# State-space scan conditioning, six-layer attention and feed-forward stack, residual add

A Trainium2 kernel in raw Bass, and a series of changes to it. Each change is traced through the code, then its result is given.

The kernel keeps the activations on chip in `res` and runs three parts in turn: `cond_block` with its `scan_phase`, then `stack`, then `add_input`. In each part every engine has its own instruction stream, and only semaphores order them; `wait_for` drops a wait whose count is a plain integer of 0 or less. The scan walks `S` = 32 steps with two slots in buffers such as `x_now`, `u` and `h`: PE projects and sums, the scalar engine copies and forms `u`, DVE updates `h`, and the Pool engine builds `cdiag`. The stack walks `NG` groups of four tiles, with the attention of group `i`, the output projection and normalisation of group `i - 1` and the feed-forward of group `i - 2` in one `body(i)`. The products of the last two all pass through the single PSUM tensor `pg`, so each write of it must follow the read of the product before.

## The inputs

The reference program's inputs, by name, type and shape:

~~~text
x: float32 [128, 32, 128]
cond_2048: float32 [128, 256]
L0_cond_W_in: float32 [512, 128]
L0_cond_W_conv: float32 [256, 1, 4]
L0_cond_b_conv: float32 [256]
L0_cond_ln_g: float32 [256]
L0_cond_ln_b: float32 [256]
L0_cond_W_xproj: float32 [48, 256]
L0_cond_W_dt: float32 [16, 16]
L0_cond_b_dt: float32 [16]
L0_cond_A_log: float32 [16]
L0_cond_D: float32 [256]
L0_cond_W_out: float32 [128, 256]
L0_ffn_Wqkv: float32 [6, 128, 3072]
L0_ffn_q_scale: float32 [6, 64]
L0_ffn_k_scale: float32 [6, 64]
L0_ffn_Wo: float32 [6, 1024, 128]
L0_ffn_ln_g: float32 [6, 128]
L0_ffn_ln_b: float32 [6, 128]
L0_ffn_W1: float32 [6, 128, 682]
L0_ffn_b1: float32 [6, 682]
L0_ffn_W2: float32 [6, 341, 128]
L0_ffn_b2: float32 [6, 128]
~~~

## The kernel

This version passes the check below. Parts that the changes do not touch are left out, as marked.

~~~python
from contextlib import ExitStack
import numpy as np
import concourse.bass as bass
from concourse import mybir
F32 = mybir.dt.float32
BF16 = mybir.dt.bfloat16
ALU = mybir.AluOpType
ACT = mybir.ActivationFunctionType
AX = mybir.AxisListType
P = 128
B, S, DM = 128, 32, 128
DI, DS, TAPS = 256, 16, 4
NPROJ = 3 * DS
DEPTH, HEADS, DH = 6, 16, 64
INNER = HEADS * DH
HID = 341
QK_SCALE = 8.0
TOKENS = B * S
TILE_B = P // S
GT = 4
GTOK = GT * P
TILES = TOKENS // P
GROUPS = TILES // GT
NG = DEPTH * GROUPS
NT = NG * GT
HP = HEADS // 2
HBLK = [(0, 128), (128, 128), (256, HID - 256)]
LN_EPS = 1e-5
NORM_SHIFT = 20
NEG = -1e30
ROT_OPS = 6
FFN_DMAS = 10
EXP_LN = "natural_log_exp_and_others"
def wait_for(eng, sem, count):
    if isinstance(count, int) and count <= 0:
        return
    eng.wait_ge(sem, count)
def cond_block(nc, d, res):
    with ExitStack() as ctx:
        def sb(name, shape, dt=F32):
            return ctx.enter_context(nc.sbuf_tensor(name, shape, dt))
        def pb(name, shape):
            return ctx.enter_context(nc.psum_tensor(name, shape, F32))
        def sem(name):
            return ctx.enter_context(nc.semaphore(name))
# ... lines 46 to 63 left out
        temb = sb("c_temb", [P, DI])
        tap_bias = sb("c_tap_bias", [P, TAPS, DI])
        tap_tmp = sb("c_tap_tmp", [P, DI])
        x_ring = sb("c_x_ring", [P, 4, DM])
        xT_ring = sb("c_xT_ring", [DM, 4, P])
        xn = sb("c_xn", [P, S, DI])
        gate = sb("c_gate", [P, S, DI])
        pre = sb("c_pre", [P, 2, DI])
        stats = sb("c_stats", [P, 2, 6])
        mv_t = sb("c_mv_t", [P, 2, 2])
        mv = sb("c_mv", [P, S, 2])
        rstd = sb("c_rstd", [P, S])
        ln_tmp = sb("c_ln_tmp", [P, S])
        sqs = sb("c_sqs", [P, DI])
        nrm = sb("c_nrm", [P, S])
        eps_c = sb("c_eps", [P, 1])
        pconv = pb("c_pconv", [P, 512])
        pgate = pb("c_pgate", [P, 512])
        ptr = pb("c_ptr", [P, 512])
# ... lines 83 to 90 left out
        x_transposed = sem("c_x_transposed")
        xT_ready = sem("c_xT_ready")
        oldest_read = sem("c_oldest_read")
        conv_done = sem("c_conv_done")
        gate_done = sem("c_gate_done")
        pre_ready = sem("c_pre_ready")
        silu_done = sem("c_silu_done")
        gate_ready = sem("c_gate_ready")
        stats_done = sem("c_stats_done")
        aggr_done = sem("c_aggr_done")
        mv_done = sem("c_mv_done")
        ln_done = sem("c_ln_done")
        rstd_ready = sem("c_rstd_ready")
        norm_chain = sem("c_norm_chain")
        sq_done = sem("c_sq_done")
        nrm_ready = sem("c_nrm_ready")
        with nc.Block() as block:
            @block.sync
            def _(sp):
# ... lines 110 to 151 left out
                def transpose_x(t, k):
                    if isinstance(t, int) and t >= S:
                        return
                    pe.wait_ge(x_loaded[k], (t // 4 + 1) * 16)
                    wait_for(pe, xT_ready, t)
                    pe.transpose(ptr[:, 0:P], x_ring[:, k, :], ident[:]).then_inc(x_transposed, 1)
                def step(t, k, more):
                    pe.wait_ge(xT_ready, t + 1)
                    wait_for(pe, pre_ready, t)
                    for tap in range(TAPS):
                        one = pe.matmul(pconv[:, 0:DI], xT_ring[:, (k + 1 + tap) % 4, :], wtap[:, tap, :],
                                        start=(tap == 0), stop=(tap == TAPS - 1))
                        if tap == 0:
                            one.then_inc(oldest_read, 1)
                    one.then_inc(conv_done, 1)
                    if more:
                        transpose_x(t + 1, (k + 1) % 4)
                    wait_for(pe, gate_ready, t)
                    pe.matmul(pgate[:, 0:DI], xT_ring[:, k, :], winT[:, 2:4, :], start=True, stop=True)\
                        .then_inc(gate_done, 1)
# ... lines 172 to 180 left out
            def _(act):
                act.wait_ge(set_up, 1)
                act.copy(winT[:].rearrange("m r p -> m (r p)"), ptr[:]).then_inc(set_up_used, 1)
                act.wait_ge(set_up, 2)
                act.copy(woutT[:].rearrange("p f m -> p (f m)"), pconv[:, 0:2 * P]).then_inc(set_up_used, 1)
                act.copy(proj_w[:, :, 0:2 * DS],
                         pconv[:, 256:256 + 2 * NPROJ].rearrange("p (f n) -> p f n", f=2)[:, :, 0:2 * DS])\
# ... lines 188 to 191 left out
                def xT_copy(t, k):
                    act.wait_ge(x_transposed, t + 1)
                    wait_for(act, oldest_read, t)
                    if not isinstance(t, int) or t >= 4:
                        wait_for(act, gate_done, t - 3)
                    act.copy(xT_ring[:, k, :], ptr[:, 0:P]).then_inc(xT_ready, 1)
                def step(t, k, more):
                    if more:
                        xT_copy(t + 1, (k + 1) % 4)
                    act.wait_ge(pre_ready, t + 1)
                    act.activation(xn[:, bass.ds(t, 1), :].rearrange("p o c -> p (o c)"), pre[:, k % 2, :], ACT.Silu)\
                        .then_inc(silu_done, 1)
                    act.wait_ge(gate_done, t + 1)
                    act.activation(gate[:, bass.ds(t, 1), :].rearrange("p o c -> p (o c)"), pgate[:, 0:DI], ACT.Silu)\
                        .then_inc(gate_ready, 1)
# ... lines 207 to 215 left out
                act.preload_act_table_set(EXP_LN)
                act.wait_ge(mv_done, S)
                act.activation(ln_tmp[:], mv[:, :, 1], ACT.Ln, bias=eps_c[:]).then_inc(ln_done, 1)
                act.wait_ge(ln_done, 1)
                act.activation(rstd[:], ln_tmp[:], ACT.Exp, scale=-0.5).then_inc(rstd_ready, 1)
# ... lines 221 to 226 left out
            def _(dve):
                dve.wait_ge(small_loaded, 8 * 16)
                dve.wait_ge(set_up_used, 1)
                for k in range(TAPS):
                    dve.tensor_tensor(wtap[:, k, :], winT[:, 0:2, :].rearrange("m r p -> m (r p)"), wconv[:, :, k],
                                      ALU.mult).then_inc(taps_ready, 1)
                done = 0
                for t in range(TAPS):
                    dve.tensor_tensor(tap_tmp[:], temb[:], wconv[:, :, TAPS - 1 - t], ALU.mult).then_inc(chain, 1)
                    done += 1
                    dve.wait_ge(chain, done)
                    dve.tensor_tensor(tap_bias[:, t, :], tap_tmp[:], bconv[:] if t == 0 else tap_bias[:, t - 1, :],
                                      ALU.add).then_inc(chain, 1)
                    done += 1
                    dve.wait_ge(chain, done)
                def statistics(t, k):
                    dve.wait_ge(silu_done, t + 1)
                    wait_for(dve, aggr_done, t - 1)
                    dve.bn_stats(stats[:, k % 2, :], xn[:, bass.ds(t, 1), :].rearrange("p o c -> p (o c)"))\
                        .then_inc(stats_done, 1)
                    dve.wait_ge(stats_done, t + 1)
                    if not isinstance(t, int) or t:
                        keep(t - 1, k - 1)
                    dve.bn_aggr(mv_t[:, k % 2, :], stats[:, k % 2, :]).then_inc(aggr_done, 1)
                def keep(t, k):
                    dve.wait_ge(aggr_done, t + 1)
                    dve.tensor_copy(mv[:, bass.ds(t, 1), :].rearrange("p o c -> p (o c)"), mv_t[:, k % 2, :])\
                        .then_inc(mv_done, 1)
                def step(t, k):
                    dve.wait_ge(conv_done, t + 1)
                    wait_for(dve, silu_done, t - 1)
                    bias = tap_bias[:, min(t, TAPS - 1) if isinstance(t, int) else TAPS - 1, :]
                    dve.tensor_tensor(pre[:, k % 2, :], pconv[:, 0:DI], bias, ALU.add).then_inc(pre_ready, 1)
                for t in range(4):
                    step(t, t)
                    if t:
                        statistics(t - 1, t - 1)
                with dve.Fori(1, S // 4) as i:
                    for k in range(4):
                        step(i * 4 + k, k)
                        statistics(i * 4 + k - 1, (k - 1) % 4)
                statistics(S - 1, (S - 1) % 4)
                keep(S - 1, (S - 1) % 4)
                dve.wait_ge(rstd_ready, 1)
                with dve.Fori(0, S) as t:
                    x_t = xn[:, bass.ds(t, 1), :].rearrange("p o c -> p (o c)")
                    wait4 = t * 4
                    dve.tensor_scalar(x_t, x_t, mv[:, bass.ds(t, 1), 0], rstd[:, bass.ds(t, 1)],
                                      ALU.subtract, ALU.mult).then_inc(norm_chain, 1)
                    dve.wait_ge(norm_chain, wait4 + 1)
                    dve.tensor_tensor(x_t, x_t, lng[:], ALU.mult).then_inc(norm_chain, 1)
                    dve.wait_ge(norm_chain, wait4 + 2)
                    dve.tensor_tensor(x_t, x_t, lnb[:], ALU.add).then_inc(norm_chain, 1)
                    dve.wait_ge(norm_chain, wait4 + 3)
                    dve.tensor_tensor(sqs[:], x_t, x_t, ALU.mult).then_inc(sq_done, 1)
                    dve.wait_ge(sq_done, t + 1)
                    dve.reduce_sum(nrm[:, bass.ds(t, 1)], sqs[:], AX.X).then_inc(norm_chain, 1)
                    dve.wait_ge(norm_chain, wait4 + 4)
                dve.tensor_scalar(nrm[:], nrm[:], 1e-19, 1.0, ALU.max, ALU.min).then_inc(norm_chain, 1)
                dve.wait_ge(nrm_ready, 2)
                dve.tensor_scalar(neg_a[:], neg_a[:], -0.01, None, ALU.mult).then_inc(chain, 1)
        scan_phase(nc, ctx, sb, sem, pb, dict(ident=ident, xn=xn, gate=gate, nrm=nrm, neg_a=neg_a, proj_w=proj_w,
                                              woutT=woutT, bdt=bdt, dskip=dskip, ptr=ptr, pproj=pgate, res=res))
def scan_phase(nc, ctx, sb, sem, pb, a):
    ident, xn, gate, nrm, neg_a = a["ident"], a["xn"], a["gate"], a["nrm"], a["neg_a"]
    proj_w, woutT, bdt, dskip, ptr, pproj, res = (a[k] for k in "proj_w woutT bdt dskip ptr pproj res".split())
    NS = DS * DI
# ... lines 294 to 318 left out
    with nc.Block() as block:
        @block.tensor
        def _(pe):
            def project(t, k):
                pe.wait_ge(x_copied, t + 1)
                wait_for(pe, xT_copied, t)
                for f in range(2):
                    last = pe.transpose(ptr[:, f * P:(f + 1) * P], x_now[:, k, f * P:(f + 1) * P], ident[:])
                last.then_inc(xT_done, 1)
                pe.wait_ge(xT_copied, t + 1)
                wait_for(pe, proj_read, 2 * t)
                wait_for(pe, dt_pre, t)
                for f in range(2):
                    last = pe.matmul(pproj[:, 0:NPROJ], xnT[:, f, :], proj_w[:, f, :], start=(f == 0), stop=(f == 1))
                last.then_inc(proj_done, 1)
            def y_product(t, k):
                pe.wait_ge(cdiag_ready, t + 1)
                pe.wait_ge(h_ready, t + 1)
                wait_for(pe, z_sum, t - 1)
                for s in range(DS):
                    last = pe.matmul(py[k][:, 0:DI], cdiag[:, k, s, :], h[:, k, s, :], start=(s == 0),
                                     stop=(s == DS - 1))
                last.then_inc(y_done, 1)
            def output(t, k):
                pe.wait_ge(z_ready, t + 1)
                wait_for(pe, zT_copied, t)
                for f in range(2):
                    last = pe.transpose(pzT[:, f * P:(f + 1) * P], z[:, k, f * P:(f + 1) * P], ident[:])
                last.then_inc(zT_done, 1)
                pe.wait_ge(zT_copied, t + 1)
                wait_for(pe, res_written, t)
                for f in range(2):
                    last = pe.matmul(pout[:, 0:P], woutT[:, f, :], zT[:, f, :], start=(f == 0), stop=(f == 1))
                last.then_inc(out_done, 1)
            project(0, 0)
            project(1, 1)
            y_product(0, 0)
            with pe.Fori(0, S // 2 - 1) as i:
                for k in range(2):
                    t = i * 2 + k + 1
                    project(t + 1, k)
                    y_product(t, 1 - k)
                    output(t - 1, k)
            y_product(S - 1, 1)
            output(S - 2, 0)
            output(S - 1, 1)
        @block.scalar
        def _(act):
            def front(t, k):
                wait_for(act, u_ready, DS * (t - 1))
                wait_for(act, xT_done, t - 1)
                wait_for(act, dx_ready, t - 1)
                act.copy(x_now[:, k, :], at(xn, t)).then_inc(x_copied, 1)
                act.wait_ge(xT_done, t + 1)
                act.copy(xnT[:].rearrange("p f b -> p (f b)"), ptr[:, 0:2 * P]).then_inc(xT_copied, 1)
                act.wait_ge(dt_pre, t + 1)
                act.activation(dtt[:], dtp[:], ACT.Tanh).then_inc(dt_tanh, 1)
            def outer(t, k):
                act.wait_ge(proj_read, 2 * t + 1)
                act.wait_ge(x_copied, t + 1)
                wait_for(act, h_cell, DS * (t - 1))
                for s in range(DS):
                    act.activation(u[:, k, s, :], x_now[:, k, :], ACT.Copy, scale=bd[:, k, s:s + 1])\
                        .then_inc(u_ready, 1)
            def back(t, k):
                act.wait_ge(zT_done, t + 1)
                act.copy(zT[:].rearrange("p f b -> p (f b)"), pzT[:, 0:2 * P]).then_inc(zT_copied, 1)
                act.wait_ge(out_done, t + 1)
                act.copy(res[:].rearrange("p (b t) -> p b t", t=S)[:, :, bass.ds(t, 1)],
                         pout[:, 0:P].rearrange("p (b o) -> p b o", o=1)).then_inc(res_written, 1)
            front(0, 0)
            outer(0, 0)
            front(1, 1)
            with act.Fori(0, S // 2 - 1) as i:
                for k in range(2):
                    t = i * 2 + k + 1
                    outer(t, 1 - k)
                    front(t + 1, k)
                    back(t - 1, k)
            outer(S - 1, 1)
            back(S - 2, 0)
            back(S - 1, 1)
        @block.gpsimd
        def _(pool):
            pool.memset(h[:, 1, :, :], 0.0).then_inc(zeroed, 1)
            def step(t, k):
                wait_for(pool, z_sum, t - 1)
                pool.wait_ge(x_copied, t + 1)
                pool.tensor_tensor(dx[:, k, :], x_now[:, k, :], dskip[:], ALU.mult).then_inc(dx_ready, 1)
                pool.wait_ge(proj_read, 2 * t + 2)
                wait_for(pool, y_done, t - 1)
                pool.tensor_tensor(cdiag[:, k, :, :], ident[:].unsqueeze(1).to_broadcast([P, DS, P]),
                                   cm[:, k, :].unsqueeze(2).to_broadcast([P, DS, P]), ALU.mult)\
                    .then_inc(cdiag_ready, 1)
# ... lines 413 to 418 left out
        def _(dve):
            def project(t, k):
                dve.wait_ge(proj_done, t + 1)
                wait_for(dve, u_ready, DS * (t - 1))
                dve.tensor_scalar(bd[:, k, :], pproj[:, 0:DS], nrm[:, bass.ds(t, 1)], None, ALU.mult)\
                    .then_inc(proj_read, 1)
                wait_for(dve, cdiag_ready, t - 1)
                dve.tensor_copy(cm[:, k, :], pproj[:, DS:2 * DS]).then_inc(proj_read, 1)
                dve.tensor_tensor(dtp[:], pproj[:, 2 * DS:NPROJ], bdt[:], ALU.add).then_inc(dt_pre, 1)
            def set_decay(t, k):
                dve.wait_ge(dt_tanh, t + 1)
                dve.tensor_tensor(decay[:, k, :], dtt[:], neg_a[:], ALU.mult).then_inc(decay_ready, 1)
                dve.wait_ge(decay_ready, 2 * t + 1)
                dve.tensor_scalar(decay[:, k, :], decay[:, k, :], 1.0, None, ALU.add).then_inc(decay_ready, 1)
            def scan(t, k):
                dve.wait_ge(decay_ready, 2 * t + 2)
                wait_for(dve, h_ready, t)
                wait_for(dve, y_done, t - 1)
                for s in range(DS):
                    dve.wait_ge(u_ready, DS * t + s + 1)
                    dve.scalar_tensor_tensor(h[:, k, s, :], h[:, 1 - k, s, :], decay[:, k, s:s + 1], u[:, k, s, :],
                                             ALU.mult, ALU.add).then_inc(h_cell, 1)
                dve.wait_ge(h_cell, DS * (t + 1))
                flat = h[:, k, :, :].rearrange("p s c -> p (s c)")
                dve.tensor_scalar(flat, flat, 10.0, -10.0, ALU.min, ALU.max).then_inc(h_ready, 1)
            def gated(t, k):
                dve.wait_ge(y_done, t + 1)
                dve.wait_ge(dx_ready, t + 1)
                wait_for(dve, zT_done, t - 1)
                dve.tensor_tensor(z[:, k, :], py[k][:, 0:DI], dx[:, k, :], ALU.add).then_inc(z_sum, 1)
                dve.wait_ge(z_sum, t + 1)
                dve.tensor_tensor(z[:, k, :], z[:, k, :], at(gate, t), ALU.mult).then_inc(z_ready, 1)
            def front(t, k):
                project(t, k)
                set_decay(t, k)
# ... lines 454 to 456 left out
            front(1, 1)
            def pair(i):
                for k in range(2):
                    t = i * 2 + k + 1
                    scan(t, 1 - k)
                    front(t + 1, k)
                    gated(t - 1, k)
# ... lines 464 to 469 left out
def stack(nc, d, res):
    with ExitStack() as ctx:
        def sb(name, shape, dt=F32):
            return ctx.enter_context(nc.sbuf_tensor(name, shape, dt))
        def pb(name, shape):
            return ctx.enter_context(nc.psum_tensor(name, shape, F32))
        def sem(name):
            return ctx.enter_context(nc.semaphore(name))
# ... lines 478 to 533 left out
        def group_steps(eng, body):
            body(0)
            body(1)
            with eng.Fori(2, NG) as i:
                body(i)
            body(NG)
            body(NG + 1)
        class Live:
            def __init__(self, i, j):
                k = i if isinstance(i, int) else 2
                n = k * GT + j
                last = NG if isinstance(i, int) else NG + 9
                nt = last * GT
                self.qkv = n < nt
                self.score = 1 <= n <= nt
                self.pv = 2 <= n <= nt + 1
                self.prev = 1 <= k <= last
                self.prev2 = 2 <= k <= last + 1
        with nc.Block() as block:
            @block.sync
            def _(sp):
# ... lines 555 to 557 left out
                def of(name, l):
                    ap = d[name][bass.ds(l, 1)]
                    return ap.rearrange("o a b -> (o a) b") if len(ap.shape) == 3 else ap
                def load_qkv(l, slot):
                    sp.dma_start(wqkv[:, bass.ds(slot, 1), :].rearrange("p o n -> p (o n)"), of("Wqkv", l))\
                        .then_inc(s["wqkv_loaded"], 16)
                    for c, name in enumerate(("q_scale", "k_scale")):
                        sp.dma_start(qk_scale[:, bass.ds(slot, 1), c, :].rearrange("p o n -> p (o n)"),
                                     of(name, l).to_broadcast([P, DH])).then_inc(s["qk_scale_loaded"], 16)
                def load_wo(l):
                    sp.dma_start(wo[:], of("Wo", l).rearrange("(h p) m -> p h m", p=P)).then_inc(s["wo_loaded"], 16)
# ... lines 569 to 590 left out
                def next_layer(l):
                    sp.wait_ge(s["wo_done"], l * GROUPS)
                    load_wo(l)
                    sp.wait_ge(s["res_ready"], l * GROUPS + GROUPS)
                    load_ffn(l)
                def layer_after(l):
                    sp.wait_ge(s["v_full"], l * TILES + 1)
                    sp.wait_ge(s["rot_ready"], (l * GROUPS + 1) * ROT_OPS)
                    load_qkv(l + 1, (l + 1) % 2)
                with sp.Fori(1, DEPTH - 1) as l:
# ... lines 601 to 604 left out
            def _(pe):
                def qkv(i, j):
                    n = i * GT + j
                    l, u = i // GROUPS, 3 * j
# ... lines 609 to 621 left out
                def transposes(n, c, ready, free, done):
                    pe.wait_ge(s[ready], n + 1)
                    wait_for(pe, s[free[0]], free[1])
                    for hp in range(HP):
                        last = pe.transpose(px[:, hp * P:(hp + 1) * P], qk_r[:, c, hp * P:(hp + 1) * P], ident[:])
                    last.then_inc(s[done], 1)
# ... lines 628 to 639 left out
                def weigh_values(n, j, scored):
                    pe.wait_ge(s["pT_done"], TILE_B * (n + 1))
                    pe.wait_ge(s["v_out"], n + 1)
                    if scored:
                        pe.wait_ge(s["tk_out"], 2 * (n + 2))
# ... lines 645 to 652 left out
                def project_out(g, lo, hi):
                    if lo == 0:
                        pe.wait_ge(s["pv_out"], GT * (g + 1))
                        pe.wait_ge(s["wo_loaded"], (g // GROUPS + 1) * 16)
                        wait_for(pe, s["res_ready"], g + GROUPS)
                    for hp in range(lo, hi):
                        last = pe.matmul(pg[:], wo[:, hp, :], oT[:, hp, :, :].rearrange("p t n -> p (t n)"),
                                         start=(hp == 0), stop=(hp == HP - 1))
                    if hi == HP:
                        last.then_inc(s["wo_done"], 1)
                def subtract_mean(g):
                    pe.wait_ge(s["fs_ready"], 2 * (g + 1))
                    pe.wait_ge(s["res_attn"], g + 1)
                    pe.matmul(pg[:], center[:], fs[:], start=True, stop=True).then_inc(s["center_done"], 1)
                def variance(g):
                    pe.wait_ge(s["fsq_ready"], g + 1)
                    pe.matmul(pg[:], mean[:], fsq[:], start=True, stop=True).then_inc(s["var_done"], 1)
                def gate_block(g, k):
                    if k == 0:
                        pe.wait_ge(s["fn_ready"], g + 1)
                        pe.wait_ge(s["ffn_loaded"], (g // GROUPS + 1) * FFN_DMAS * 16)
                    wait_for(pe, s["gate_out"], 3 * g + k)
                    at, m = HBLK[k]
                    pe.matmul(pg[0:m, :], w1[:, HID + at:HID + at + m], fn[:], start=True, stop=True)\
                        .then_inc(s["gate_done"], 1)
                def a_block(g, k):
                    if k == 0:
                        pe.wait_ge(s["gate_out"], 3 * g + 3)
                    wait_for(pe, s["h_ready"], 3 * g + k)
                    at, m = HBLK[k]
                    pe.matmul(pg[0:m, :], w1[:, at:at + m], fn[:], start=True, stop=True).then_inc(s["a_done"], 1)
                def down(g):
                    pe.wait_ge(s["h_ready"], 3 * g + 3)
                    for k, (at, m) in enumerate(HBLK):
                        last = pe.matmul(pg[:], w2[0:m, k, :], gt[0:m, k, :], start=(k == 0), stop=(k == 2))
                    last.then_inc(s["w2_done"], 1)
                def body(i):
                    for j in range(GT):
# ... lines 691 to 722 left out
            def _(act):
                def square(c, k, full, n, sq_sem, sum_sem):
                    act.wait_ge(s[full], n + 1)
                    wait_for(act, s[sum_sem], n)
                    act.activation(sq[:, c, :], pa[k][:], ACT.Square).then_inc(s[sq_sem], 1)
                def inverse_norm(c, n, clamp, ln, inv):
                    act.wait_ge(s[clamp], n + 1)
                    act.activation(ln_ss[:, c, :], ss[:, c, :], ACT.Ln).then_inc(s[ln], 1)
                    act.wait_ge(s[ln], n + 1)
                    act.activation(ss[:, c, :], ln_ss[:, c, :], ACT.Exp, scale=-0.5, bias=norm_c[:])\
                        .then_inc(s[inv], 1)
                def gate_bias(g, k):
                    m = HBLK[k][1]
                    act.wait_ge(s["gate_done"], 3 * g + k + 1)
                    act.activation(gt[0:m, k, :], pg[0:m, :], ACT.Identity, bias=b1[0:m, 1, k:k + 1])\
                        .then_inc(s["gate_out"], 1)
                def body(i):
                    for j in range(GT):
                        n, live = i * GT + j, Live(i, j)
                        u = 3 * j
                        if live.qkv:
                            square(0, u % 2, "q_full", n, "sq_q", "sum_q")
                        if live.score:
                            act.wait_ge(s["tq_done"], n)
                            act.copy(qT[:].rearrange("p h n -> p (h n)"), px[:]).then_inc(s["tq_out"], 1)
                        if live.prev2 and j == 0:
                            gate_bias(i - 2, 0)
                        if live.qkv:
                            inverse_norm(0, n, "clamp_q", "ln_q", "inv_q")
                            square(1, (u + 1) % 2, "k_full", n, "sq_k", "sum_k")
                        if live.score:
                            act.wait_ge(s["tk_done"], n)
                            for half in range(2):
                                rows = slice(half * DH, (half + 1) * DH)
                                act.copy(kT[rows, :, :, half, :].rearrange("p h b j -> p (h b) j"),
                                         px[rows, :].rearrange("p (h j) -> p h j", j=S)).then_inc(s["tk_out"], 1)
                        if live.prev and j == 3:
                            act.wait_ge(s["center_done"], i)
                            act.copy(fc[:], pg[:]).then_inc(s["fc_ready"], 1)
                            act.wait_ge(s["fc_ready"], i)
                            act.activation(fsq[:], fc[:], ACT.Square).then_inc(s["fsq_ready"], 1)
                        if live.prev2 and j == 0:
                            gate_bias(i - 2, 1)
                        if live.qkv:
                            inverse_norm(1, n, "clamp_k", "ln_k", "inv_k")
                            act.wait_ge(s["v_full"], n + 1)
                            act.copy(v[:, j, :], pa[(u + 2) % 2][:]).then_inc(s["v_out"], 1)
                        if live.prev2 and j == 0:
                            gate_bias(i - 2, 2)
                        if live.score:
                            act.wait_ge(s["sub_done"], n)
                            act.activation(pr[:], sm[:], ACT.Exp, scale=QK_SCALE).then_inc(s["exp_done"], 1)
                        if live.prev2 and j == 0:
                            act.wait_ge(s["gate_out"], 3 * (i - 1))
                            act.activation(gt[:], gt[:], ACT.Gelu).then_inc(s["gelu_done"], 1)
                            act.preload_act_table_set(EXP_LN)
                        if live.prev and j == 3:
                            act.wait_ge(s["var_done"], i)
                            act.activation(frs[:], pg[:], ACT.Ln, bias=eps_c[:]).then_inc(s["fln_done"], 1)
                            act.wait_ge(s["fln_done"], i)
                            act.activation(frs[:], frs[:], ACT.Exp, scale=-0.5).then_inc(s["frs_ready"], 1)
                        if live.pv:
                            act.wait_ge(s["pv_done"], n - 1)
                            if j == 2 and live.prev:
                                act.wait_ge(s["wo_done"], i)
                            act.copy(oT[:, :, (j - 2) % GT, :], px[:].rearrange("p (h n) -> p h n", n=P))\
                                .then_inc(s["pv_out"], 1)
# ... lines 790 to 793 left out
            def _(dve):
                def sum_squares(c, n, sq_sem, sum_sem, clamp, inv):
                    dve.wait_ge(s[sq_sem], n + 1)
                    wait_for(dve, s[inv], n)
                    dve.reduce_sum(ss[:, c, :], heads(sq[:, c, :]), AX.X).then_inc(s[sum_sem], 1)
                    dve.wait_ge(s[sum_sem], n + 1)
                    dve.tensor_scalar(ss[:, c, :], ss[:, c, :], 2.0 ** NORM_SHIFT, 1e-24 * 2.0 ** NORM_SHIFT,
                                      ALU.mult, ALU.max).then_inc(s[clamp], 1)
                def normalise(c, k, n, inv, sin, norm):
                    dve.wait_ge(s[inv], n + 1)
                    wait_for(dve, s[sin], 2 * n)
                    dve.tensor_tensor(heads(qk_n[:, c, :]), heads(pa[k][:]), over(ss[:, c, :], DH), ALU.mult)\
                        .then_inc(s[norm], 1)
                def times_cos(c, i, n, norm, done, cos):
                    dve.wait_ge(s[norm], n + 1)
                    dve.wait_ge(s["rot_ready"], ROT_OPS * (i + 1))
                    wait_for(dve, s[done], n)
                    dve.tensor_tensor(heads(qk_r[:, c, :]), heads(qk_n[:, c, :]), per_head(rot[:, 2 * c, :]), ALU.mult)\
                        .then_inc(s[cos], 1)
                def gated(g, k):
                    m = HBLK[k][1]
                    if k == 0:
                        dve.wait_ge(s["gelu_done"], g + 1)
                    dve.wait_ge(s["a_done"], 3 * g + k + 1)
                    dve.scalar_tensor_tensor(gt[0:m, k, :], pg[0:m, :], b1[0:m, 0, k:k + 1], gt[0:m, k, :],
                                             ALU.add, ALU.mult).then_inc(s["h_ready"], 1)
                def body(i):
                    for j in range(GT):
                        n, live = i * GT + j, Live(i, j)
                        u = 3 * j
                        if live.qkv:
                            sum_squares(0, n, "sq_q", "sum_q", "clamp_q", "inv_q")
                        if live.pv:
                            dve.wait_ge(s["exp_done"], n - 1)
                            dve.reduce_sum(den[:], keys(pr[:]), AX.X).then_inc(s["den_done"], 1)
                            dve.wait_ge(s["den_done"], n - 1)
                            dve.reciprocal(rden[:], den[:]).then_inc(s["rden_done"], 1)
                        if live.qkv:
                            normalise(0, u % 2, n, "inv_q", "sin_q", "norm_q")
                        if live.prev2 and j == 2:
                            dve.wait_ge(s["w2_done"], i - 1)
                            r = res[:, bass.ds((i - 2) % GROUPS * GTOK, GTOK)]
                            dve.scalar_tensor_tensor(r, pg[:], ln_par[:, 2:3], r, ALU.add, ALU.add)\
                                .then_inc(s["res_ready"], 1)
                        if live.prev2 and j == 1:
                            gated(i - 2, 0)
                        if live.qkv:
                            sum_squares(1, n, "sq_k", "sum_k", "clamp_k", "inv_k")
                            times_cos(0, i, n, "norm_q", "tq_done", "cos_q")
                            normalise(1, (u + 1) % 2, n, "inv_k", "sin_k", "norm_k")
                        if live.pv:
                            dve.wait_ge(s["probs_done"], n - 1)
                            wait_for(dve, s["pv_done"], n - 2)
                            for b in range(TILE_B):
                                rows = slice(b * S, (b + 1) * S)
                                dve.transpose(pT[rows, :, rows], pr[rows, :]).then_inc(s["pT_done"], 1)
                        if live.prev2 and j == 1:
                            gated(i - 2, 1)
                        if live.qkv:
                            times_cos(1, i, n, "norm_k", "tk_done", "cos_k")
                        if live.prev2 and j == 1:
                            gated(i - 2, 2)
                        if live.score:
                            dve.wait_ge(s["scores_done"], n)
                            dve.tensor_reduce(top[:], keys(ps[:]), AX.X, ALU.max).then_inc(s["top_done"], 1)
                            dve.wait_ge(s["top_done"], n)
                            wait_for(dve, s["exp_done"], n - 1)
                            dve.tensor_tensor(keys(sm[:]), keys(ps[:]), over(top[:], S), ALU.subtract)\
                                .then_inc(s["sub_done"], 1)
                        if live.prev and j == 2:
                            dve.wait_ge(s["wo_done"], i)
                            r = res[:, bass.ds((i - 1) % GROUPS * GTOK, GTOK)]
                            dve.tensor_tensor(r, pg[:], r, ALU.add).then_inc(s["res_attn"], 1)
                        if live.prev and j == 3:
                            dve.wait_ge(s["frs_ready"], i)
                            if not isinstance(i, int) or i >= 2:
                                dve.wait_ge(s["a_done"], 3 * (i - 1))
                            dve.wait_ge(s["ffn_loaded"], ((i - 1) // GROUPS + 1) * FFN_DMAS * 16)
                            dve.tensor_tensor(fn[:], fc[:], frs[:], ALU.mult).then_inc(s["fn_mul"], 1)
                            dve.wait_ge(s["fn_mul"], i)
                            dve.tensor_scalar(fn[:], fn[:], ln_par[:, 0:1], ln_par[:, 1:2], ALU.mult, ALU.add)\
                                .then_inc(s["fn_ready"], 1)
                dve.memset(eps_c[:], LN_EPS).then_inc(s["zeroed"], 1)
                dve.memset(norm_c[:], 0.5 * NORM_SHIFT * float(np.log(2.0))).then_inc(s["zeroed"], 1)
                dve.memset(gt[:], 0.0).then_inc(s["zeroed"], 1)
                dve.wait_ge(s["const_loaded"], 5 * 16)
                dve.tensor_copy(ident_b[:], ident[:]).then_inc(s["mask_ready"], 1)
                dve.tensor_copy(mask_b[:], mask_f[:]).then_inc(s["mask_ready"], 1)
                dve.memset(top[:], 0.0).then_inc(s["res_ready"], GROUPS)
                group_steps(dve, body)
            @block.gpsimd
            def _(pool):
                def shift(n, j):
                    if isinstance(n, int) and n >= NT:
                        return
                    at = (n % TILES) * P
                    pool.wait_ge(s["res_ready"], n // GT + 1)
                    if not isinstance(n, int) or n >= GT:
                        pool.wait_ge(s["v_full"], n - GT + 1)
                    pool.tensor_copy(xs[0:64, j, :], res[0:64, bass.ds(at, P)]).then_inc(s["xs_ready"], 1)
                    pool.wait_ge(s["xs_ready"], 2 * n + 1)
                    late(xs[64:P, j, :], res[64:P, bass.ds(at, P)]).then_inc(s["xs_ready"], 1)
                    pool.wait_ge(s["xs_ready"], 2 * n + 2)
                def late(dst, src):
                    dst = dst.rearrange("p (b t) -> p b t", t=S)
                    src = src.rearrange("p (b t) -> p b t", t=S)
                    return pool.tensor_copy(dst[:, :, 1:S], src[:, :, 0:S - 1])
                def rotate(c, n, norm, cos, sin, rot_done, tr):
# ... lines 902 to 910 left out
                    pool.wait_ge(s[cos], n + 1)
                    pool.tensor_tensor(qk_r[:, c, :], qk_r[:, c, :], qk_t[:, c, :], ALU.add).then_inc(s[rot_done], 1)
                def body(i):
                    for j in range(GT):
                        n, live = i * GT + j, Live(i, j)
                        if live.qkv and j == 0:
# ... lines 917 to 920 left out
                            for c in range(2):
# ... lines 922 to 924 left out
                                for f in range(2):
                                    to, frm = slice(f * DH // 2, (f + 1) * DH // 2), slice((1 - f) * DH // 2, (2 - f) * DH // 2)
                                    pool.tensor_tensor(rot[:, 2 * c + 1, to], rot_const[:, 2 * c + 1, to], sc[:, frm],
                                                       ALU.mult).then_inc(s["rot_ready"], 1)
                            pool.wait_ge(s["rot_ready"], ROT_OPS * (i + 1))
                        if live.pv:
# ... lines 931 to 955 left out
def add_input(nc, d, res):
    with ExitStack() as ctx:
        def sb(name, shape):
            return ctx.enter_context(nc.sbuf_tensor(name, shape, F32))
        def sem(name):
            return ctx.enter_context(nc.semaphore(name))
# ... lines 962 to 965 left out
        pt = [ctx.enter_context(nc.psum_tensor(f"o_pt{k}", [P, GTOK], F32)) for k in range(2)]
# ... lines 967 to 976 left out
                def load(g, k):
                    wait_for(sp, added, g - 1)
                    sp.dma_start(x_in[:, k], one(x_v, g)).then_inc(x_loaded[k], 16)
                def store(g, k):
                    sp.wait_ge(added, g + 1)
                    sp.dma_start(one(out_v, g), out[:, k]).then_inc(stored[k], 16)
# ... lines 983 to 993 left out
            def _(act):
                def body(g, k):
                    wait_for(act, turned, g - 1)
                    act.copy(src[:, k, :], res[:, bass.ds(g * GTOK, GTOK)]).then_inc(src_ready, 1)
                body(0, 0)
                body(1, 1)
                with act.Fori(1, GROUPS // 2) as i:
                    for k in range(2):
                        body(i * 2 + k, k)
# ... lines 1003 to 1005 left out
                def body(g, k):
                    pe.wait_ge(src_ready, g + 1)
                    wait_for(pe, added, g - 1)
                    for c in range(GT):
                        last = pe.transpose(pt[k][:, c * P:(c + 1) * P], src[:, k, c * P:(c + 1) * P], ident[:])
                    last.then_inc(turned, 1)
# ... lines 1012 to 1017 left out
            def _(dve):
                def body(g, k, i):
                    dve.wait_ge(turned, g + 1)
                    dve.wait_ge(x_loaded[k], 16 * (i + 1))
                    wait_for(dve, stored[k], 16 * i)
                    dve.tensor_tensor(out[:, k].rearrange("p c m -> p (c m)"), pt[k][:],
                                      x_in[:, k].rearrange("p c m -> p (c m)"), ALU.add).then_inc(added, 1)
                body(0, 0, 0)
                body(1, 1, 0)
                with dve.Fori(1, GROUPS // 2) as i:
                    for k in range(2):
                        body(i * 2 + k, k, i)
def build(nc, d):
    with ExitStack() as ctx:
        ctx.enter_context(nc.allow_non_contiguous_dma(reason="small parameters laid out as columns"))
        res = ctx.enter_context(nc.sbuf_tensor("res", [DM, TOKENS], F32))
        cond_block(nc, d, res)
        stack(nc, d, res)
        add_input(nc, d, res)
_INS = {
# ... lines 1038 to 1044 left out
def _shape_constants():
# ... lines 1046 to 1059 left out
    rot = np.tile(rot, (P // S, 1))
    return {"ident": eye, "center": eye - mean, "mean": mean, "mask": mask.astype(f), "rot": rot.astype(f)}
def kernel(**inputs):
# ... lines 1063 to 1068 left out
    for name, a in arrays.items():
        maps[f"in_{name}"] = a
        d[name] = nc.dram_tensor(f"in_{name}", a.shape, mybir.dt.from_np(a.dtype), kind="ExternalInput").ap()
    d["out"] = nc.dram_tensor("out_0", (B, S, DM), F32, kind="ExternalOutput").ap()
# ... lines 1073 to 1076 left out
~~~

## The check

Each version is built for the chip and then run in the instruction-level simulator with its race detector on. The run must end, and the outputs must be finite and agree with the reference within bounds. A version can fail by a data race (a PSUM bank conflict among them), a semaphore race, a deadlock, NaN or inf, wrong values, a read of memory that it has not written, or a refusal by the build. The simulator fills memory that was never written with NaN and refuses most reads of bytes that still belong to an earlier tile.

## Change 1, to the kernel above

~~~diff
--- before.py
+++ after.py
@@ -353,12 +353,15 @@
             project(0, 0)
             project(1, 1)
             y_product(0, 0)
-            with pe.Fori(0, S // 2 - 1) as i:
+            def pair(i):
                 for k in range(2):
                     t = i * 2 + k + 1
                     project(t + 1, k)
                     y_product(t, 1 - k)
                     output(t - 1, k)
+            pair(0)
+            with pe.Fori(1, S // 2 - 1) as i:
+                pair(i)
             y_product(S - 1, 1)
             output(S - 2, 0)
             output(S - 1, 1)
@@ -389,12 +392,15 @@
             front(0, 0)
             outer(0, 0)
             front(1, 1)
-            with act.Fori(0, S // 2 - 1) as i:
+            def pair(i):
                 for k in range(2):
                     t = i * 2 + k + 1
                     outer(t, 1 - k)
                     front(t + 1, k)
                     back(t - 1, k)
+            pair(0)
+            with act.Fori(1, S // 2 - 1) as i:
+                pair(i)
             outer(S - 1, 1)
             back(S - 2, 0)
             back(S - 1, 1)
@@ -671,14 +677,16 @@
                     if k == 0:
                         pe.wait_ge(s["fn_ready"], g + 1)
                         pe.wait_ge(s["ffn_loaded"], (g // GROUPS + 1) * FFN_DMAS * 16)
-                    wait_for(pe, s["gate_out"], 3 * g + k)
+                    else:
+                        pe.wait_ge(s["gate_out"], 3 * g + k)
                     at, m = HBLK[k]
                     pe.matmul(pg[0:m, :], w1[:, HID + at:HID + at + m], fn[:], start=True, stop=True)\
                         .then_inc(s["gate_done"], 1)
                 def a_block(g, k):
                     if k == 0:
                         pe.wait_ge(s["gate_out"], 3 * g + 3)
-                    wait_for(pe, s["h_ready"], 3 * g + k)
+                    else:
+                        pe.wait_ge(s["h_ready"], 3 * g + k)
                     at, m = HBLK[k]
                     pe.matmul(pg[0:m, :], w1[:, at:at + m], fn[:], start=True, stop=True).then_inc(s["a_done"], 1)
                 def down(g):
~~~

The change takes the first `pair` of the scan out of the PE and scalar loops, and makes `gate_block` and `a_block` skip their `gate_out` and `h_ready` waits at `k == 0`. Two things are to be checked: whether the remaining waits at `k == 0` order each write of `pg` after its last read, and whether `pair(0)` with plain integers keeps every semaphore count.

At `k == 0` the dropped waits asked for `3 * g` of `gate_out` and of `h_ready`. `gate_block(g, 0)` still awaits `fn_ready` of `g + 1`, which DVE raises in `body(g + 1)` at `j == 3` behind `frs_ready`, so the `Ln` that reads the variance from `pg` is over. For `g` of 0 both dropped counts are 0; otherwise DVE earlier in that body awaited `gelu_done` of `g`, raised behind `act.wait_ge(s["gate_out"], 3 * (i - 1))`, here `3 * g`, and `w2_done` of `g`, raised by `down(g - 1)` behind `h_ready` of `3 * g`. Both dropped counts are already reached. `a_block(g, 0)` still awaits `gate_out` of `3 * g + 3`, so `gate_bias(g, 2)` has read `pg`.

The loops ran `i` from 0 to 14. `pair(0)` and 14 trips issue the same 15 pairs, so `project` and `front` still cover `t` from 0 to 31. With integers `wait_for` drops only counts of 0, such as `h_cell` in `outer(1, 1)`, which any semaphore meets. No `then_inc` is lost.

Verdict: it passes the check.

Result: the version passed the check.

## Change 2, on top of change 1

~~~diff
--- before.py
+++ after.py
@@ -392,15 +392,12 @@
             front(0, 0)
             outer(0, 0)
             front(1, 1)
-            def pair(i):
+            with act.Fori(0, S // 2 - 1) as i:
                 for k in range(2):
                     t = i * 2 + k + 1
                     outer(t, 1 - k)
                     front(t + 1, k)
                     back(t - 1, k)
-            pair(0)
-            with act.Fori(1, S // 2 - 1) as i:
-                pair(i)
             outer(S - 1, 1)
             back(S - 2, 0)
             back(S - 1, 1)
~~~

The change puts the scalar engine's first scan pair back into its `Fori`, which starts at 0 again, while PE keeps its peeled `pair(0)`. Two things are to be checked: whether the register-valued waits in `outer`, `front` and `back` are satisfiable at the first iteration, where `DS * (t - 1)` is 0, and whether the scalar engine's semaphore counts match those PE expects for every `t`.

In the first trip `i` is 0 and `t` is 1, so `outer(1, 1)` awaits `h_cell` of `DS * 0`. The value is in a register, so `wait_for` issues the wait, and a semaphore at 0 meets it at once. `front(2, 0)` awaits `u_ready` of 16, `xT_done` of 1 and `dx_ready` of 1, raised by `outer(0, 0)`, PE's `project(0, 0)` and the Pool engine's product for step 0. `back(0, 0)` awaits `zT_done` and `out_done` of 1 from PE's `output(0, 0)`. That needs DVE's `gated(0, 0)`, which stands behind DVE's `front(2, 0)` and its `dt_tanh` of 3; the scalar engine raises that ahead of `back(0, 0)`.

The loop makes 15 trips with two values of `k`, so `t` runs from 1 to 30. With the calls outside it, `front`, `outer` and `back` each cover 0 to 31: `x_copied`, `xT_copied`, `zT_copied` and `res_written` reach 32, `u_ready` 512. PE's waits compare counts such as `x_copied` of `t + 1`, whichever loop form raised them.

Verdict: it passes the check.

Result: the version passed the check.

## Change 3, to the kernel above

~~~diff
--- before.py
+++ after.py
@@ -769,6 +769,11 @@
                             act.copy(v[:, j, :], pa[(u + 2) % 2][:]).then_inc(s["v_out"], 1)
                         if live.prev2 and j == 0:
                             gate_bias(i - 2, 2)
+                        if live.prev and j == 3:
+                            act.wait_ge(s["center_done"], i)
+                            act.copy(fc[:], pg[:]).then_inc(s["fc_ready"], 1)
+                            act.wait_ge(s["fc_ready"], i)
+                            act.activation(fsq[:], fc[:], ACT.Square).then_inc(s["fsq_ready"], 1)
                         if live.score:
                             act.wait_ge(s["sub_done"], n)
                             act.activation(pr[:], sm[:], ACT.Exp, scale=QK_SCALE).then_inc(s["exp_done"], 1)
@@ -831,12 +836,11 @@
                         if live.qkv:
                             normalise(0, u % 2, n, "inv_q", "sin_q", "norm_q")
                         if live.prev2 and j == 2:
-                            dve.wait_ge(s["w2_done"], i - 1)
-                            r = res[:, bass.ds((i - 2) % GROUPS * GTOK, GTOK)]
-                            dve.scalar_tensor_tensor(r, pg[:], ln_par[:, 2:3], r, ALU.add, ALU.add)\
-                                .then_inc(s["res_ready"], 1)
-                        if live.prev2 and j == 1:
-                            gated(i - 2, 0)
+                            gated(i - 2, 2)
+                        if live.prev and j == 3:
+                            dve.wait_ge(s["wo_done"], i)
+                            r = res[:, bass.ds((i - 1) % GROUPS * GTOK, GTOK)]
+                            dve.tensor_tensor(r, pg[:], r, ALU.add).then_inc(s["res_attn"], 1)
                         if live.qkv:
                             sum_squares(1, n, "sq_k", "sum_k", "clamp_k", "inv_k")
                             times_cos(0, i, n, "norm_q", "tq_done", "cos_q")
~~~

The change adds an `fc` and `fsq` block on the scalar engine at `j == 3`, and on DVE replaces the `res_ready` update and `gated(i - 2, 0)` with `gated(i - 2, 2)` and a `res_attn` update. Two things are to be checked: whether `gated` runs once per `k`, in step with `a_done`, and whether `res_attn`, `res_ready`, `fc_ready` and `fsq_ready` rise once per group.

`gated` now runs at `j == 1` for `k` of 1 and 2 and at `j == 2` for 2 again; `gated(i - 2, 0)` is gone. `a_block(0, 1)` awaits `h_ready` of 1, and `gated(0, 1)` awaits `a_done` of 2, which that block would raise. That circle needs `live.prev2`, so it waits for `body(2)`.

In `body(1)`, `live.prev` is true. At `j == 2` DVE awaits `wo_done` of 1, adds `pg` into `res` and raises `res_attn` to 1, which lets `subtract_mean(0)` write `pg`. At `j == 3` the added block awaits the same `wo_done` of 1, already met, and reads all of `pg`. DVE awaits `center_done` nowhere; `frs_ready`, which descends from it, is awaited only further down. Nothing orders PE's write and DVE's read of one bank, which the Trainium skill's page "PSUM — Partial Sum Buffer" gives as a collision on the chip.

The scalar engine's second `fc` block comes later: it stands behind `inverse_norm(1, ...)`, whose `clamp_k` DVE raises after the added read.

Verdict: it fails with a data race.

Result: the version failed with a data race.

~~~text
PsumBankConflict: PSUM bank conflict (core 0): DVE READ(pg) and the earlier PE WRITE(pg) both use PSUM bank 7, partitions 0-31, and nothing orders them: the earlier instruction is PE instruction #1415 and engine DVE is only synchronized with PE instructions through #1404. Two engines may not access one 2048-byte PSUM bank within the same 32-partition quadrant at the same time, reads included and whether or not their bytes overlap (here partitions 0-127 on PE and 0-127 on DVE): the bank is one single-ported RAM per partition and the hardware does not arbitrate. On trn2 the NEFF runs to completion and NRT reports TRAINIUM_NC_ERROR_TYPE_PSUM_COLLISION (NRT_EXEC_COMPLETED_WITH_ERR, code 1004), a colliding read can return corrupted data and a colliding Activation or DVE write is mostly dropped; measured for every pairing of a PE write, an Activation read or write and a DVE read or write in one block, clean across quadrants and across banks. Order the two with a semaphore wait, or put them on different banks. (neuron-cc's scheduler fences such pairs, in a pass concourse does not run; Tile serializes the accesses to each PSUM bank.)
[cut]
~~~
